# A change to a kernel

A Trainium2 kernel in raw Bass. Each change is traced through the code before it is run; then its result is given, and at the end why.

## The kernel

This version passes the check below. Parts that the changes do not touch are left out, as marked.

~~~python
from contextlib import ExitStack
import numpy as np
import concourse.bass as bass
from concourse import mybir
F32 = mybir.dt.float32
BF16 = mybir.dt.bfloat16
I32 = mybir.dt.int32
U8 = mybir.dt.uint8
ALU = mybir.AluOpType
ACT = mybir.ActivationFunctionType
X_AXIS = mybir.AxisListType.X
P = 128
SEQUENCES, TOKENS, WIDTH = 16, 128, 256
KB = WIDTH // P
STREAMS = 4
ROUNDS = SEQUENCES // STREAMS
PAIRS = STREAMS // 2
BOTH = [(2 * p, 2 * p + 1) for p in range(PAIRS)]
# ... lines 19 to 21 left out
WARM_Z, WARM_T, WARM_O, WARM_R = (4, 2, 2, 2), {"0": 14, "1": 6, "1f": 6, "2": 6, "3": 6}, 10, (0, 0, 4, 0)
# ... lines 23 to 54 left out
    out, at = {}, 0
# ... lines 56 to 62 left out
    def __init__(self, jobs, slots):
        self.place, self.uses = {}, [0] * slots
        for n, job in enumerate(jobs):
            assert job not in self.place, job
            self.uses[n % slots] += 1
            self.place[job] = (n % slots, self.uses[n % slots])
def each(*names):
    return [(name, s) for name in names for s in range(STREAMS)]
def pairwise(*names):
    return [(name, s) for pair in BOTH for name in names for s in pair]
def units(groups):
    return [(s, g) for s in range(STREAMS) for g in range(groups)]
TAGS = ["0", "0f", "1", "1f", "2", "2f", "3", "3f"]
def program(nc, A):
    BETWEEN = {"1": {7: [("1 out", 0)], 8: [("1 out", 1)]}, "1f": {8: [("1f out", 0)], 9: [("1f out", 1)]},
               "3": {12: [("3 out", 0)], 13: [("3 out", 1)]}}
    TURNED_BETWEEN = {"1": {6: [("1 o", s, a) for s in BOTH[0] for a in range(2)]}, "1f": {7: [("1f o", s) for s in BOTH[0]]},
                      "3": {11: [("3 o", s) for s in BOTH[0]]}}
    def attn(layer, groups, per=1):
        order = units(groups)
        return [job for t in range(2, len(order) + 2)
                for job in [(f"{layer} av",) + order[t - 2] + (a,) for a in range(per)] + BETWEEN.get(layer, {}).get(t, [])]
    def narrow_attn(layer, groups):
        order = units(groups)
        return [job for t in range(2, len(order) + 3)
                for job in ([(f"{layer} av",) + order[t - 2]] if t < len(order) + 2 else [])
                + ([(f"{layer} ao",) + order[t - 3]] if t >= 3 else []) + BETWEEN.get(layer, {}).get(t, [])]
    def turns_of(layer, groups):
        order = units(groups)
        return [job for t in range(1, len(order) + 1)
# ... lines 93 to 106 stand in the diff
        [("0 s",) + u for u in units(2)] + [("1 q",) + u for u in units(2)] + [("1 s",) + u for u in units(2)]
        + each("1f rows") + [("1f s",) + u for u in units(2)] + [("1f gu",) + u for u in units(2)]
        + [("2 s",) + u for u in units(1)] + [("3 s",) + u for u in units(4)] + each("3f h"))
    turn_jobs = (
        turns_of("0", 2) + each("0f onehot")
        + [("1 q",) + u + (a,) for u in units(2) for a in range(2)]
        + turns_of("1", 2) + [("1 o", s, a) for s in BOTH[1] for a in range(2)]
        + each("1f qk") + turns_of("1f", 2) + later("1f o") + each("1f h")
        + [("1f m",) + u for u in units(2)]
        + [("2 t",) + u + (0,) for u in units(1)] + turns_of("3", 4) + later("3 o"))
    general, score, turn = (Ring(jobs, 2) for jobs in (general_jobs, score_jobs, turn_jobs))
    powers = [(n, p) for n in ["0", "0f", "1", "1f", "1f h", "2", "2f", "3", "3f"] for p in range(PAIRS)]
    normalised = [(n, s) for n in TAGS for s in range(STREAMS)]
    biased = [(n, s) for n in ["0", "1f", "2f", "3"] for s in range(STREAMS)]
    weighted_rows = [(n, s) for n in ["1f z", "1f h"] for s in range(STREAMS)]
    act_reads = [("1 q",) + u for u in units(2)] + each("1f rows")
    attention = [(tag, s, g) for tag, groups in (("0", 2), ("1", 2), ("1f", 2), ("2", 1), ("3", 4))
                 for s, g in units(groups)]
    prob_jobs = [(tag, s, g, a) for tag, s, g in attention for a in range(1 if tag == "2" else 2)]
    with ExitStack() as ctx:
        def sb(name, cols, dt=F32):
            return ctx.enter_context(nc.sbuf_tensor(name, [P, cols], dt))
        def sem(name):
            return ctx.enter_context(nc.semaphore(name))
        const = sb("const", width(CONST_NAMES))
        C = columns(const, CONST_NAMES)
        at_kT = width(CONST_NAMES[:[n for n, _ in CONST_NAMES].index("cos_kT")])
        cos_sin_kT = const[:, at_kT:at_kT + 2 * P]
        constb = sb("constb", 2 * P, BF16)
        ident_b, causal_b = constb[:, 0:P], constb[:, P:2 * P]
        rows = sb("rows", width(ROW_NAMES))
        R = columns(rows, ROW_NAMES)
# ... lines 139 to 155 left out
        zT = per_stream("zT", WIDTH)
# ... lines 157 to 168 left out
        var_eps, rstd = sb("var_eps", 4 * PAIRS), sb("rstd", 4 * PAIRS)
        square_sum = sb("square_sum", STREAMS)
        small = sb("small", (6 * 8 + 3) * STREAMS)
        largest, less_gate = sb("largest", STREAMS), sb("less_gate", STREAMS)
        squares = sb("squares", 64 * STREAMS)
        expert_w = sb("expert_w", EXPERTS * STREAMS)
        seg_i, keep_i, pad_i = sb("seg_i", STREAMS, I32), sb("keep_i", STREAMS * P, U8), sb("pad_i", STREAMS * P, I32)
        seg_f, seg_lo = sb("seg_f", STREAMS), sb("seg_lo", STREAMS)
        valid = sb("valid", STREAMS)
        above, below = sb("above", STREAMS * P), sb("below", STREAMS * P)
        mask1, mask2, mask3 = (per_stream(n, P, BF16) for n in ("mask1", "mask2", "mask3"))
        shifted = sb("shifted", 2 * GROUP * P)
        probs = sb("probs", 4 * 4 * P)
        narrow_out = sb("narrow_out", 2 * GROUP * SLOT)
        peak = sb("peak", 2 * GROUP)
        inverse = sb("inverse", 2 * GROUP)
        q_rows, q_swap = shifted, probs
        tiny = sb("tiny", 10)
        score_psum = [ctx.enter_context(nc.psum_tensor(f"score_psum{i}", [P, 1024], F32)) for i in range(2)]
        turn_psum = [ctx.enter_context(nc.psum_tensor(f"turn_psum{i}", [P, 512], F32)) for i in range(2)]
        general_psum = [ctx.enter_context(nc.psum_tensor(f"general_psum{i}", [P, 512], F32)) for i in range(2)]
        for ring, name, banks in ((score, "score", score_psum), (turn, "turn", turn_psum), (general, "general", general_psum)):
            ring.banks = banks
            ring.filled = [sem(f"{name}_filled{i}") for i in range(2)]
            ring.emptied = [sem(f"{name}_emptied{i}") for i in range(2)]
        loaded = {n: sem(f"{n}_loaded") for n in
                  ["w0", "w0f", "w1", "w1f", "wm", "w2f", "w3", "w3f", "const", "constb", "rows", "prep"]}
        x_loaded, cx_loaded, cxT_loaded = ([sem(f"{n}_loaded{s}") for s in range(STREAMS)] for n in ("x", "cx", "cxT"))
        masks_loaded, x_stored = sem("masks_loaded"), sem("x_stored")
        prep_filled, prep_steps, prep_done = sem("prep_filled"), sem("prep_steps"), sem("prep_done")
        vec_steps = sem("vec_steps")
# ... lines 200 to 205 stand in the diff
        gates_in, gates_exp = sem("gates_in"), sem("gates_exp")
        z_squared, h_squared = sem("z_squared"), sem("h_squared")
        onehot_ready = sem("onehot_ready")
        rows_ready = sem("rows_ready")
        router_exp = sem("router_exp")
        tanh_done = sem("tanh_done")
        x_free = sem("x_free")
        keys_copied, keys_turned = sem("keys_copied"), sem("keys_turned")
        keys_ready = sem("keys_ready")
        relu_squared = sem("relu_squared")
        mask_steps, masks_ready = sem("mask_steps"), sem("masks_ready")
        ones_ready, holds = sem("ones_ready"), sem("holds")
        def count(r, events, *event):
            return r * len(events) + events.index(event) + 1
        def nth(r, s):
            return r * STREAMS + s + 1
        waited = {}
        def wait_slot(eng, semaphore, r, uses, k):
            if waited.get((eng, semaphore.name), 0) < k:
                waited[eng, semaphore.name] = k
                eng.wait_ge(semaphore, r * uses + k)
        def filled(eng, ring, r, *job):
            slot, k = ring.place[job]
            wait_slot(eng, ring.filled[slot], r, ring.uses[slot], k)
            return ring.banks[slot]
        def hold(eng):
            eng.sem_inc(holds, 1)
        def free(eng, ring, r, *job):
            slot, k = ring.place[job]
            wait_slot(eng, ring.emptied[slot], r, ring.uses[slot], k)
# ... lines 236 to 279 left out
        def _(sp):
# ... lines 281 to 305 left out
            def store(r):
                for s in range(STREAMS):
                    moved(sp, general, r, "3f out", s)
                    hold(sp)
# ... lines 310 to 317 left out
            with sp.Fori(0, ROUNDS - 1) as r:
                sp.wait_ge(masks_ready, r + 1)
                hold(sp)
                sp.wait_ge(z_ready, count(r, normalised, "0f", STREAMS - 1))
                hold(sp)
# ... lines 323 to 325 left out
                for s in (STREAMS - 1, STREAMS - 2):
                    filled(sp, general, r, "2 av", s, 0, 0)
                    hold(sp)
                for s in range(STREAMS):
                    load_rows(s, bass.ds(r * STREAMS + (STREAMS + s), 1))
                for s in range(STREAMS):
                    filled(sp, general, r, "3 k", s)
                    hold(sp)
# ... lines 334 to 338 left out
        def _(pool):
# ... lines 340 to 353 left out
            def power(r, name, n=2):
                for p in range(PAIRS):
                    pool.wait_ge(power_in, count(r, powers, name, p))
                    nc.gpsimd.tensor_tensor(rstd[:, 4 * p:4 * p + n], var_eps[:, 4 * p:4 * p + n], minus_half[:, 0:n],
                                            ALU.pow).then_inc(power_out, 1)
            def add_bias(r, tag, tile, bias, done=x_biased):
                for s in range(STREAMS):
                    pool.wait_ge(z_ready, count(r, normalised, tag, s))
                    nc.gpsimd.tensor_tensor(tile[s][:, :], tile[s][:, :], bias, ALU.add).then_inc(done, 1)
            with pool.Fori(0, ROUNDS) as r:
                power(r, "0")
                pool.wait_ge(masks_loaded, r * 48 + 48)
                hold(pool)
                nc.gpsimd.tensor_copy(seg_f[:, :], seg_i[:, :]).then_inc(mask_steps, 1)
                pool.wait_ge(mask_steps, r * 3 + 1)
                hold(pool)
                nc.gpsimd.tensor_scalar(seg_lo[:, :], seg_f[:, :], float(LOOKBACK), None, ALU.subtract)
                for s in range(STREAMS):
                    own = slice(s * P, s * P + P)
                    nc.gpsimd.tensor_scalar(above[:, own], C["key"], seg_f[:, s:s + 1], MASKED, ALU.is_gt, ALU.mult)
                    nc.gpsimd.tensor_scalar(mask2[s][:, :], keep_i[:, own], 1.0, -MASKED, ALU.subtract, ALU.mult)
                    ins = nc.gpsimd.tensor_scalar(mask3[s][:, :], pad_i[:, own], 0.0, MASKED, ALU.is_equal, ALU.mult)
                ins.then_inc(mask_steps, 1)
                pool.wait_ge(mask_steps, r * 3 + 2)
                hold(pool)
                for s in range(STREAMS):
                    own = slice(s * P, s * P + P)
                    ins = nc.gpsimd.tensor_scalar(below[:, own], C["key"], seg_lo[:, s:s + 1], MASKED, ALU.is_lt, ALU.mult)
                ins.then_inc(mask_steps, 1)
                for s in range(STREAMS):
                    nc.gpsimd.tensor_tensor(mask3[s][:, :], mask3[s][:, :], causal_b, ALU.add)
                pool.wait_ge(mask_steps, r * 3 + 3)
                for s in range(STREAMS):
                    own = slice(s * P, s * P + P)
                    ins = nc.gpsimd.tensor_tensor(mask1[s][:, :], above[:, own], below[:, own], ALU.add)
                ins.then_inc(masks_ready, 1)
                add_bias(r, "0", x_in, R["b_v"], x_in_biased)
                for s in range(STREAMS):
                    pool.wait_ge(x_in_biased, nth(r, s))
# ... lines 393 to 398 stand in the diff
                    nc.gpsimd.tensor_tensor(both, both, cos_sin_kT[KVC:P, :], ALU.mult).then_inc(keys_turned, 1)
                    pool.wait_ge(keys_turned, nth(r, s))
                    nc.gpsimd.tensor_tensor(kcT[s][KVC:P, :], both[:, 0:P], both[:, P:2 * P], ALU.add).then_inc(keys_ready, 1)
                pool.wait_ge(keys_ready, nth(r, STREAMS - 1))
                hold(pool)
                power(r, "1")
                power(r, "1f", 4)
                power(r, "1f h")
                for s in range(STREAMS):
                    moved(pool, general, r, "1f out", s)
                    nc.gpsimd.tensor_tensor(x[s][:, :], x[s][:, :], hres[s][:, :], ALU.add).then_inc(x_biased, 1)
                power(r, "2")
                power(r, "2f")
                add_bias(r, "2f", x, R["bias2"])
                power(r, "3")
                add_bias(r, "3", x, R["b_o"])
                power(r, "3f")
        @block.scalar
        def _(act):
            for name in ("const", "w0"):
                act.wait_ge(loaded[name], 16)
            act.wait_ge(prep_done, 4)
            def copy_out(r, ring, job, out, source=lambda bank: bank[:, :]):
                bank = filled(act, ring, r, *job)
                nc.scalar.activation(out, source(bank), ACT.Copy).then_inc(emptied(ring, *job), 1)
            def turned(r, name, streams=range(STREAMS)):
                for s in streams:
                    copy_out(r, general, (name, s), zT[s][:, :], lambda bank: bank[:, 0:WIDTH])
            def biased_blocks(r, name, out, func, bias):
                for s in range(STREAMS):
                    bank = filled(act, general, r, name, s)
# ... lines 430 to 463 left out
            with act.Fori(0, ROUNDS) as r:
# ... lines 465 to 483 left out
                for s in range(STREAMS):
                    act.wait_ge(z_ready, count(r, normalised, "0f", s))
# ... lines 486 to 497 left out
                for pair in BOTH:
# ... lines 499 to 520 left out
                exponentials(r, "1", 2, float((HD1 + ROPE) ** -0.5), narrow=False, between=[(5, lambda: outputs1(BOTH[0]))])
                outputs1(BOTH[1])
                for pair in BOTH:
# ... lines 524 to 547 left out
                exponentials(r, "1f", 2, (2 * RD) ** -0.5, between=[(6, lambda: heads_turned("1f o", BOTH[0]))])
                square_h(BOTH[0])
                heads_turned("1f o", BOTH[1])
                square_h(BOTH[1])
# ... lines 552 to 575 left out
                for pair in BOTH:
# ... lines 577 to 579 left out
                exponentials(r, "3", 4, HD3 ** -0.5, between=[(10, lambda: heads_turned("3 o", BOTH[0]))])
                heads_turned("3 o", BOTH[1])
                for pair in BOTH:
# ... lines 583 to 587 left out
        def _(vec):
# ... lines 589 to 604 left out
            for i, (w, tmp) in enumerate(((W3F["fc"], probs[:, 0:KB * FF3]), (W3F["proj"], probs[:, 0:FB3 * WIDTH]))):
                prep(V.scalar_tensor_tensor(out=tmp, in0=w, scalar=-1.0, in1=w, op0=ALU.mult, op1=ALU.max))
                prep(V.tensor_reduce(total[:, i:i + 1], tmp, X_AXIS, ALU.add))
# ... lines 608 to 612 left out
            prep(V.tensor_reduce(alpha, heads(tmp, KB), X_AXIS, ALU.add))
            prep(V.tensor_scalar(alpha, alpha, 1.0 / WIDTH, None, ALU.mult))
            prep(V.tensor_scalar(tmp, w, 0.0, 2.0, ALU.is_ge, ALU.mult))
            for b in range(KB):
                own = slice(b * WIDTH, (b + 1) * WIDTH)
                ins = V.tensor_scalar(tmp[:, own], tmp[:, own], -1.0, alpha[:, b:b + 1], ALU.add, ALU.mult)
            prep(ins)
            prep(V.tensor_tensor(tmp, tmp, w, ALU.subtract))
            prep(V.tensor_tensor(w, tmp, w, ALU.add))
# ... lines 622 to 628 left out
            for i, w in enumerate((W3F["fc"], W3F["proj"])):
# ... lines 630 to 633 left out
                prep(V.tensor_tensor(w, w, tmp, ALU.add))
# ... lines 635 to 662 left out
            def step(key, ins):
                steps[0] += 1
                marks[key if isinstance(key, tuple) else (key,)] = steps[0]
                ins.then_inc(vec_steps, 1)
            def after(r, *key):
                vec.wait_ge(vec_steps, r * STEPS + marks[key])
# ... lines 669 to 671 left out
            def z_of(r, tag, source, s):
                vec.wait_ge(power_out, count(r, powers, tag, s // 2))
                V.tensor_scalar(z[s][:, :], source[s][:, :], mean_var[:, 2 * s:2 * s + 1], root(s), ALU.subtract, ALU.mult)\
                    .then_inc(z_ready, 1)
            def by_pairs(*stages, last=None, part=None):
                if part:
                    for stage in (stages if part[1] == "first" else (last,)):
                        for s in BOTH[part[0]]:
                            stage(s)
                    return
                for p in range(PAIRS + 1):
# ... lines 683 to 686 left out
                    if p and last:
                        for s in (2 * p - 2, 2 * p - 1):
                            last(s)
# ... lines 690 to 693 left out
            def normalise(r, tag, source, made=None, before=(), also=None, finish=None, while_asked=None, part=None):
# ... lines 695 to 698 left out
                def mean_of(s):
                    after(r, "stats", tag, s)
                    hold(vec)
                    step(("mean", tag, s), V.bn_aggr(mean_var[:, 2 * s:2 * s + 2], stats[s][:, :]))
                def ask(s):
                    if s % 2:
                        after(r, "mean", tag, s)
# ... lines 706 to 709 left out
                        V.tensor_scalar(var_eps[:, at:at + 2], variances, EPS, None, ALU.add).then_inc(power_in, 1)
                by_pairs(*before, stats_of, mean_of, ask, *([while_asked] if while_asked else []), last=finish or (lambda s: z_of(r, tag, source, s)),
# ... lines 712 to 714 left out
            def update(r, job, bias=None):
                def stage(s):
                    bank = filled(vec, general, r, job, s)
                    if bias is not None:
                        vec.wait_ge(x_biased, count(r, biased, bias, s))
                    V.tensor_tensor(x[s][:, :], x[s][:, :], bank[:, 0:WIDTH], ALU.add).then_inc(emptied(general, job, s), 1)
# ... lines 721 to 723 left out
            def soften(r, tag, s, g, n):
# ... lines 725 to 732 left out
                after(r, "peak", tag, s, g)
                V.tensor_tensor(heads(shifted[:, slot * 1024:slot * 1024 + n * P], n), heads(bank[:, 0:n * P], n),
                                spread(top, P), ALU.subtract).then_inc(emptied(score, *job), 1)
            def divide(r, tag, s, g, a, n, cols, out):
# ... lines 737 to 742 left out
                after(r, "inverse", tag, s, g, a)
                out(result[:, :, 0:cols], inv).then_inc(emptied(general, *job), 1)
            def divide_narrow(r, tag, s, g, out):
# ... lines 746 to 751 left out
                after(r, "inverse", tag, s, g)
# ... lines 753 to 770 left out
                V.tensor_tensor(target, turning, repeat(cosine, n), ALU.mult)
                V.tensor_tensor(tmp[:, :, 0:half], turning[:, :, half:width], repeat(sine[:, 0:half], n), ALU.mult)
                V.tensor_tensor(tmp[:, :, half:width], turning[:, :, 0:half], repeat(sine[:, half:width], n), ALU.mult)\
                    .then_inc(slot_free, 1)
            with vec.Fori(0, ROUNDS) as r:
                steps[0] = 0
                for s in range(STREAMS):
                    vec.wait_ge(x_loaded[s], r * 16 + 16)
                normalise(r, "0", x_in)
                for s in KEYS_BY_VECTOR:
                    bank = filled(vec, general, r, "0 k", s)
                    out = big[s][:, 0:4 * P].rearrange("p (b e k) -> p b e k", b=KB, e=2)
                    for b in range(KB):
                        for e, mask in enumerate(("even", "odd")):
                            ins = V.tensor_scalar(out[:, b, e, :], bank[:, b * P:b * P + P], W0["b_k"][:, b:b + 1], C[mask],
                                                  ALU.add, ALU.mult)
                    ins.then_inc(emptied(general, "0 k", s), 1)
                vec.wait_ge(masks_loaded, r * 48 + 48)
                V.tensor_reduce(valid[:, :], heads(keep_i[:, :], STREAMS), X_AXIS, ALU.max)
                def divide_small(tag):
                    return lambda s, g: divide_narrow(r, tag, s, g, heads_out[s][:, 0:WIDTH].rearrange(
                        "p (c h j) -> p c h j", c=KB, h=GROUP)[:, :, 4 * g:4 * g + 4, :])
                def plus_attention(s):
                    if s == 0:
                        vec.wait_ge(x_free, r + 1)
                    moved(vec, general, r, "0 ao", s, 1)
                    vec.wait_ge(x_biased, count(r, biased, "0", s))
                    step(("x0", s), V.tensor_tensor(x[s][:, :], x_in[s][:, :], heads_out[s][:, 0:WIDTH], ALU.add))
                def finish0(pair, which):
                    normalise(r, "0f", x, lambda s: after(r, "x0", s), [plus_attention], part=(pair, which))
                attend(r, "0", 2, GROUP, divide_small("0"), after_normal=[(7, lambda: finish0(0, "first")), (8, lambda: finish0(0, "last"))])
# ... lines 802 to 810 stand in the diff
                        step("diff", ins)
                    ins = V.scalar_tensor_tensor(out=cell(0)[:, s * 8:s * 8 + 8], in0=bank[:, P:P + N_SEL], scalar=-2.0,
                                                 in1=sel_const[:, P:P + N_SEL], op0=ALU.mult, op1=ALU.add)
                    ins.then_inc(emptied(general, "0f sel", s), 1)
                after(r, "diff")
                chosen, lora = heads(sel[:, :], STREAMS)[:, :, 0:64], heads(sel[:, :], STREAMS)[:, :, 64:P]
                step("square", V.tensor_tensor(heads(squares[:, :], STREAMS), chosen, chosen, ALU.mult))
                all_moved(vec, general, r, [("0f sel", s) for s in range(STREAMS)])
                vec.wait_ge(z_squared, nth(r, STREAMS - 1))
                step("length", V.tensor_tensor(of_each(0), of_each(0), spread(square_sum[:, :], N_SEL), ALU.add))
                after(r, "square")
                step("content", V.tensor_reduce(cell(1), heads(squares[:, :], STREAMS * N_SEL), X_AXIS, ALU.add))
                after(r, "length")
                step("1/length", V.reciprocal(cell(0), cell(0)))
                after(r, "1/length")
                step("ratio", V.tensor_tensor(cell(1), cell(1), cell(0), ALU.mult))
                after(r, "ratio")
                step("score", V.tensor_tensor(of_each(1), of_each(1), repeat(R["center"], STREAMS), ALU.subtract))
                after(r, "score")
                V.tensor_tensor(of_each(2), of_each(1), repeat(R["slope"], STREAMS), ALU.mult).then_inc(gates_in, 1)
                vec.wait_ge(gates_exp, r + 1)
                step("1+exp", V.tensor_scalar(cell(3), cell(3), 1.0, None, ALU.add))
                after(r, "1+exp")
                step("gate", V.reciprocal(cell(3), cell(3)))
                after(r, "gate")
                step("largest", V.tensor_reduce(largest[:, :], of_each(3), X_AXIS, ALU.max))
                after(r, "largest")
                step("-gate", V.tensor_scalar(less_gate[:, :], largest[:, :], -1.0, None, ALU.mult))
                step("are largest", V.tensor_tensor(of_each(4), of_each(3), spread(largest[:, :], N_SEL), ALU.is_ge))
                after(r, "are largest")
                step("candidates", V.tensor_tensor(of_each(4), of_each(4), repeat(C["falling"], STREAMS), ALU.mult))
                after(r, "candidates")
                step("first", V.tensor_reduce(lone(0), of_each(4), X_AXIS, ALU.max))
                after(r, "first")
                step("which", V.tensor_tensor(heads(onehot[:, :], STREAMS)[:, :, 64:72], of_each(4), spread(lone(0), N_SEL), ALU.is_equal))
                after(r, "which")
                for s in range(STREAMS):
                    V.tensor_tensor(heads(onehot[:, s * P:s * P + 64], N_SEL), heads(lora[:, s, :], N_SEL),
                                    spread(onehot[:, s * P + 64:s * P + 72], LORA), ALU.mult).then_inc(onehot_ready, 1)
                after(r, "-gate")
                def gated(s):
                    bank = filled(vec, general, r, "0f mod", s)
                    after(r, "x+(1-gate)z", s)
# ... lines 854 to 860 stand in the diff
                for i, (s, g) in enumerate(units(2)):
                    slot = score.place[("1 q", s, g)][0]
                    bank = filled(vec, score, r, "1 q", s, g)
                    vec.wait_ge(act_read, count(r, act_reads, "1 q", s, g))
                    rope = heads(q_rows[:, slot * 1024:(slot + 1) * 1024], GROUP)[:, :, KVC:P]
                    tmp = heads(q_swap[:, slot * 512:(slot + 1) * 512], GROUP)
                    rotate(r, rope, heads(bank[:, :], GROUP)[:, :, KVC:P], C["cos_q"], C["sin_q"], GROUP, ROPE, tmp,
                           emptied(score, "1 q", s, g))
                    moved(vec, score, r, "1 q", s, g)
                    V.tensor_tensor(rope, rope, tmp, ALU.add).then_inc(q_rotated, 1)
                def divide1(s, g):
                    for a in range(2):
                        at = g * 1024 + a * 4 * KVC
                        out = heads(big[s][:, at:at + 4 * KVC], 4)
                        divide(r, "1", s, g, a, 4, KVC, lambda result, inv: V.tensor_tensor(out, result, spread(inv, KVC), ALU.mult))
                def second_root(p, variances):
                    V.tensor_scalar(var_eps[:, 4 * p + 2:4 * p + 4], variances, 1.0 + EPS, EPS * EPS, ALU.mult, ALU.add)
                def weighted(s):
                    after(r, "mean", "1f", s)
                    step(("weighted", s), V.scalar_tensor_tensor(out=hrow[s][:, :], in0=x[s][:, :], scalar=mean_var[:, 2 * s:2 * s + 1],
                                                                 in1=R["ln1"], op0=ALU.subtract, op1=ALU.mult))
                def both_rows(s):
                    vec.wait_ge(power_out, count(r, powers, "1f", s // 2))
                    after(r, "weighted", s)
                    V.tensor_scalar(hrow[s][:, :], hrow[s][:, :], root(s, 1), None, ALU.mult).then_inc(rows_ready, 1)
                    z_of(r, "1f", x, s)
                def finish1(pair, which):
                    normalise(r, "1f", x, from_slot(r, "1 out"), (), second_root, both_rows, weighted, part=(pair, which))
                update1 = update(r, "1 out")
                attend(r, "1", 2, GROUP, divide1, behind=2, between=[(8, lambda: update1(0)), (9, lambda: update1(1))],
                       after_normal=[(9, lambda: finish1(0, "first"))])
                update1(2)
                finish1(0, "last")
                update1(3)
                finish1(1, "first")
                finish1(1, "last")
                for s in range(STREAMS):
                    bank = filled(vec, score, r, "1f rows", s)
                    vec.wait_ge(act_read, count(r, act_reads, "1f rows", s))
# ... lines 900 to 904 left out
                    V.tensor_tensor(rope, rope, tmp, ALU.add).then_inc(qk_ready, 1)
                def residual(s):
                    bank = filled(vec, general, r, "1f out", s)
                    V.tensor_tensor(hres[s][:, :], z[s][:, :], bank[:, 0:WIDTH], ALU.add).then_inc(emptied(general, "1f out", s), 1)
                def ask_h(s):
                    if s % 2:
                        vec.wait_ge(h_squared, nth(r, s))
                        V.tensor_scalar(var_eps[:, 2 * s - 2:2 * s], square_sum[:, s - 1:s + 1], 1.0 / WIDTH, EPS, ALU.mult, ALU.add)\
                            .then_inc(power_in, 1)
                def h_rows(s):
                    vec.wait_ge(power_out, count(r, powers, "1f h", s // 2))
# ... lines 916 to 927 left out
                for s in range(STREAMS):
                    bank = filled(vec, general, r, "1f router", s)
                    V.tensor_tensor(cell(0)[:, s * 8:s * 8 + 8], bank[:, 0:8], R["router_b"], ALU.add).then_inc(emptied(general, "1f router", s), 1)
                vec.wait_ge(router_exp, r + 1)
                step("1+exp r", V.tensor_scalar(cell(1), cell(1), 1.0, None, ALU.add))
                after(r, "1+exp r")
                step("probability", V.reciprocal(cell(1), cell(1)))
                after(r, "probability")
                def take(name, source, best, target):
                    step(name + " best", V.tensor_reduce(best, source, X_AXIS, ALU.max))
                    after(r, name + " best")
                    step(name + " are", V.tensor_tensor(of_each(2, N), source, spread(best, N), ALU.is_ge))
                    after(r, name + " are")
                    step(name + " candidates", V.tensor_tensor(of_each(2, N), of_each(2, N), repeat(C["falling"][:, 0:N], STREAMS), ALU.mult))
                    after(r, name + " candidates")
                    step(name + " first", V.tensor_reduce(lone(0), of_each(2, N), X_AXIS, ALU.max))
                    after(r, name + " first")
                    step(name, V.tensor_tensor(target, of_each(2, N), spread(lone(0), N), ALU.is_equal))
                    after(r, name)
                take("one", of_each(1, N), lone(1), of_each(3, N))
                step("without one", V.scalar_tensor_tensor(out=of_each(4, N), in0=of_each(3, N), scalar=-2.0, in1=of_each(1, N),
                                                           op0=ALU.mult, op1=ALU.add))
                after(r, "without one")
                take("two", of_each(4, N), lone(2), of_each(5, N))
                step("both", V.tensor_tensor(of_each(5, N), of_each(5, N), of_each(3, N), ALU.add))
                step("sum", V.tensor_tensor(lone(1), lone(1), lone(2), ALU.add))
                after(r, "sum")
                step("1/sum", V.reciprocal(lone(1), lone(1)))
                after(r, "1/sum")
                step("scaled", V.tensor_scalar(lone(1), lone(1), 0.5 / EXPERT_SCALE, None, ALU.mult))
                step("chosen", V.tensor_tensor(of_each(5, N), of_each(5, N), of_each(1, N), ALU.mult))
                after(r, "chosen")
                step("expert weights", V.tensor_tensor(heads(expert_w[:, :], STREAMS)[:, :, 1:8], of_each(5, N), spread(lone(1), N), ALU.mult))
                update1f = update(r, "1f moe", "1f")
                def finish1f(pair, which):
                    normalise(r, "2", x, from_slot(r, "1f moe"), part=(pair, which))
                for u, (s, g) in enumerate(units(2)):
                    job = ("1f gu", s, g)
                    slot = score.place[job][0]
                    bank = filled(vec, score, r, *job)
                    vec.wait_ge(tanh_done, count(r, units(2), s, g))
                    gu = bank[:, :].rearrange("p (e u n) -> p e u n", e=4, u=2)
                    th = heads(q_rows[:, slot * 1024:slot * 1024 + 512], 4)
                    ga = heads(q_rows[:, slot * 1024 + 512:slot * 1024 + 1024], 4)
                    step(("silu", s, g), V.scalar_tensor_tensor(out=ga, in0=th, scalar=1.0, in1=gu[:, :, 0, :],
                                                                op0=ALU.add, op1=ALU.mult))
                    after(r, "expert weights")
                    after(r, "silu", s, g)
                    for e in range(4):
                        ins = V.scalar_tensor_tensor(
                            out=big[s][:, (4 * g + e) * INNER:(4 * g + e + 1) * INNER], in0=ga[:, e, :],
                            scalar=expert_w[:, s * EXPERTS + 4 * g + e:s * EXPERTS + 4 * g + e + 1], in1=gu[:, e, 1, :], op0=ALU.mult, op1=ALU.mult)
# ... lines 980 to 988 stand in the diff
                def divide2(s, g):
                    def out(result, inv):
                        step(("kept inverse", s), V.tensor_tensor(inv, inv, valid[:, s:s + 1], ALU.mult))
                        after(r, "kept inverse", s)
                        return V.scalar_tensor_tensor(out=x[s][:, :], in0=result[:, 0, :], scalar=inv, in1=x[s][:, :],
                                                      op0=ALU.mult, op1=ALU.add)
                    divide(r, "2", s, g, 0, 1, WIDTH, out)
                attend(r, "2", 1, 1, divide2, behind=2)
                normalise(r, "2f", x, from_slot(r, "2 av", 0, 0))
                update_and_norm(r, "2f out", "2f", "3")
                def divide3(s, g):
                    divide_narrow(r, "3", s, g, heads_out[s][:, g * GROUP * HD3:(g + 1) * GROUP * HD3].rearrange(
                        "p (c h j) -> p c h j", c=2, h=HPG))
                update3 = update(r, "3 out", "3")
                def finish3(pair, which):
                    normalise(r, "3f", x, from_slot(r, "3 out"), part=(pair, which))
                attend(r, "3", 4, GROUP, divide3, between=[(13, lambda: update3(0)), (14, lambda: update3(1))],
                       after_normal=[(14, lambda: finish3(0, "first")), (15, lambda: finish3(0, "last"))])
                update3(2)
                update3(3)
                finish3(1, "first")
                finish3(1, "last")
                for s in range(STREAMS):
                    moved(vec, score, r, "3f h", s)
                    V.tensor_tensor(big[s][:, 1024:1024 + FF3], big[s][:, 0:FF3], big[s][:, 0:FF3], ALU.mult).then_inc(relu_squared, 1)
                by_pairs(update(r, "3f out"))
                assert steps[0] < STEPS, steps[0]
                vec.sem_inc(vec_steps, STEPS - steps[0])
        @block.tensor
        def _(pe):
# ... lines 1019 to 1075 left out
            def turn_z(r, name, tag, streams=range(STREAMS), warm=WARM_Z):
                for s in streams:
                    bank = job(general, r, name, s)
                    stay_warm(bank, warm[s])
                    pe.wait_ge(z_ready, count(r, normalised, tag, s))
                    done(turn_rows(bank, z[s]), general, name, s)
            def masked(bank, mask, n, last=False):
                return T.matmul(bank, ident_b, repeat(mask[:, :], n), start=True, stop=last)
# ... lines 1084 to 1146 left out
            with pe.Fori(0, ROUNDS) as r:
# ... lines 1148 to 1156 left out
                turn_z(r, "0 zT", "0", warm=(0, 0, 0, 0))
# ... lines 1158 to 1190 left out
                for pair in BOTH:
                    turn_z(r, "0f zT", "0f", pair)
# ... lines 1193 to 1205 left out
                for s in range(STREAMS):
# ... lines 1207 to 1209 left out
                    pe.wait_ge(onehot_ready, nth(r, s))
# ... lines 1211 to 1215 left out
                for pair in BOTH:
                    turn_z(r, "1 zT", "1", pair)
# ... lines 1218 to 1241 left out
                def scores1(s, g, bank):
                    if g == 0:
                        moved(pe, turn, r, "1 q", s, 1, 1)
                        pe.wait_ge(keys_ready, nth(r, s))
# ... lines 1246 to 1269 left out
                attend(r, "1", 2, GROUP, scores1, lambda s: values1[s][:, 0:KVC + 1], KVC + 1,
                       between=[(6, lambda: turn_outputs1(BOTH[0])), (7, lambda: output1(0)), (8, lambda: output1(1))])
                turn_outputs1(BOTH[1])
                for s in BOTH[1]:
                    output1(s)
                pe.wait_ge(loaded["w1f"], 16)
                for pair in BOTH:
                    for s in pair:
                        bank = job(general, r, "1f zT", s)
                        stay_warm(bank, WARM_R[s])
                        pe.wait_ge(rows_ready, count(r, weighted_rows, "1f z", s))
# ... lines 1281 to 1292 left out
                for s in range(STREAMS):
                    bank = job(turn, r, "1f qk", s)
                    pe.wait_ge(qk_ready, nth(r, s))
# ... lines 1296 to 1305 left out
                attend_narrow(r, "1f", 2, small_scores("1f", tB, causal_b), small_place, between=[
                    (7, lambda: turn_heads("1f o", "1f ao", 2, BOTH[0])),
                    (8, lambda: output("1f out", "1f o", W1F["o"], 0)), (9, lambda: output("1f out", "1f o", W1F["o"], 1))])
                turn_heads("1f o", "1f ao", 2, BOTH[1])
                for s in BOTH[1]:
                    output("1f out", "1f o", W1F["o"], s)
                for s in range(STREAMS):
                    bank = job(turn, r, "1f h", s)
                    pe.wait_ge(rows_ready, count(r, weighted_rows, "1f h", s))
                    done(turn_rows(bank, hrow[s]), turn, "1f h", s)
                for s in range(STREAMS):
                    bank = job(general, r, "1f router", s)
                    moved(pe, turn, r, "1f h", s)
                    done(rows_out(bank[:, 0:EXPERTS], zT[s], W1F["router"], EXPERTS), general, "1f router", s)
                pe.wait_ge(loaded["wm"], 16)
                order = units(2)
                for t in range(len(order) + 2):
                    if t < len(order):
                        s, g = order[t]
                        bank = job(score, r, "1f gu", s, g)
                        for q in range(2):
                            ins = rows_out(bank[:, q * 512:(q + 1) * 512], zT[s], WM["gate_up"], EXPERTS * 2 * INNER,
                                           at=g * 1024 + q * 512)
                        done(ins, score, "1f gu", s, g)
                    if 1 <= t <= len(order):
                        s, g = order[t - 1]
                        bank = job(turn, r, "1f m", s, g)
                        moved(pe, score, r, "1f gu", s, g)
                        done(turn_rows(bank, big[s][:, g * 512:(g + 1) * 512], 4), turn, "1f m", s, g)
                    if t >= 2:
                        s, g = order[t - 2]
                        if g == 1:
                            if s == STREAMS - 1:
# ... lines 1339 to 1349 stand in the diff
                    masked(bank[:, 0:P], mask2[s], 1)
                    for b in range(KB):
                        ins = T.matmul(bank[:, 0:P], zT[s][:, b * P:b * P + P], cxT[s][:, b * P:b * P + P], start=False, stop=(b == KB - 1))
                    return ins
                attend(r, "2", 1, 1, scores2, lambda s: cx[s][:, 0:WIDTH + 1], WIDTH + 1, turns=1)
                keys3_in(r, (0, 1))
                for pair in BOTH:
                    turn_z(r, "2f zT", "2f", pair)
                    for s in pair:
                        bank = job(general, r, "2f out", s)
                        moved(pe, general, r, "2f zT", s)
                        done(rows_out(bank[:, 0:WIDTH], zT[s], w2f, WIDTH), general, "2f out", s)
                keys3_in(r, (2, 3))
                for pair in BOTH:
                    turn_z(r, "3 zT", "3", pair)
                    for s in pair:
                        bank = job(general, r, "3 q", s)
                        moved(pe, general, r, "3 zT", s)
                        done(blocks_out(bank, W3["q"], WIDTH, zT[s]), general, "3 q", s)
                def scores3(s, g, bank):
                    if g == 0:
                        all_moved(pe, general, r, [("3 k", s), ("3 v", s), ("3 q", s)])
                    for q in range(2):
                        b, row = (2 * g + q) // 4, 32 * ((2 * g + q) % 4)
                        masked(bank[:, q * 512:(q + 1) * 512], mask3[s], 4)
                        ins = T.matmul(bank[:, q * 512:(q + 1) * 512], zT[s][row:row + 32, b * P:b * P + P],
                                       big[s][row:row + 32, b * 512:(b + 1) * 512], start=False, stop=True)
                    return ins
                attend_narrow(r, "3", 4, scores3, lambda g, i: (2 * g + i // HPG, i // HPG, i % HPG), between=[
                    (11, lambda: turn_heads("3 o", "3 ao", 4, BOTH[0])),
                    (12, lambda: output("3 out", "3 o", W3["o"], 0)), (13, lambda: output("3 out", "3 o", W3["o"], 1))])
                turn_heads("3 o", "3 ao", 4, BOTH[1])
                for s in BOTH[1]:
                    output("3 out", "3 o", W3["o"], s)
                for pair in BOTH:
                    turn_z(r, "3f zT", "3f", pair)
# ... lines 1386 to 1389 left out
                for s in range(STREAMS):
                    bank = job(general, r, "3f out", s)
                    pe.wait_ge(relu_squared, nth(r, s))
# ... lines 1393 to 1402 left out
def pad_rows(w, at=0):
# ... lines 1404 to 1426 left out
    I = {k: np.asarray(v) for k, v in inputs.items()}
# ... lines 1428 to 1485 left out
    data = {f"in_{n}": np.ascontiguousarray(arrays[n]) for n, _, _ in INPUT_SHAPES}
# ... lines 1487 to 1489 left out
~~~

## The check

Each version is built for the chip and then run in the instruction-level simulator with its race detector on. The run must end, and the outputs must be finite and agree with the reference within bounds. A version can fail by a data race, a semaphore race, a deadlock, NaN or inf, wrong values, a read of memory that it has not written, or a refusal by the build. The simulator fills memory that was never written with NaN and refuses most reads of bytes that still belong to an earlier tile.

## Change 1, to the kernel above

~~~diff
--- before.py
+++ after.py
@@ -93,14 +93,14 @@
                 for job in [(f"{layer} t",) + order[t - 1] + (a,) for a in range(2)] + TURNED_BETWEEN.get(layer, {}).get(t, [])]
     def later(name):
         return [(name, s) for s in BOTH[1]]
-    moe_jobs = each("1f moe")[:-1] + each("3 v") + each("1f moe")[-1:]
+    moe_jobs = each("1f moe")[:-1] + each("3 v") + [("2 zT", s) for s in BOTH[0]] + each("1f moe")[-1:]
     keys3 = each("3 k")
     general_jobs = (
         each("0 sup", "0 k", "0 v", "0 zT", "0 ref", "0 q", "0 ref rows") + narrow_attn("0", 2)
         + pairwise("0f zT", "0f sel") + each("1 k", "1 kv", "0f mod")
         + pairwise("1 zT", "1 qc") + attn("1", 2, 2) + later("1 out")
         + pairwise("1f zT", "1f kq") + narrow_attn("1f", 2) + later("1f out") + each("1f router") + moe_jobs
-        + each("2 zT") + attn("2", 1) + keys3[:2] + pairwise("2f zT", "2f out") + keys3[2:]
+        + later("2 zT") + attn("2", 1) + keys3[:2] + pairwise("2f zT", "2f out") + keys3[2:]
         + pairwise("3 zT", "3 q") + narrow_attn("3", 4) + later("3 out")
         + each("3f zT", "3f out"))
     score_jobs = (
@@ -200,6 +200,7 @@
         power_in, power_out = sem("power_in"), sem("power_out")
         z_ready = sem("z_ready")
         x_in_biased = sem("x_in_biased")
+        z_added = sem("z_added")
         x_biased = sem("x_biased")
         act_read = sem("act_read")
         q_rotated, qk_ready = sem("q_rotated"), sem("qk_ready")
@@ -393,6 +394,11 @@
                     moved(pool, general, r, "0 ref rows", s)
                     nc.gpsimd.tensor_tensor(x_in[s][:, :], x_in[s][:, :], z[s][:, :], ALU.add).then_inc(x_biased, 1)
                 power(r, "0f")
+                for s in range(STREAMS):
+                    pool.wait_ge(z_ready, count(r, normalised, "0f", s))
+                    nc.gpsimd.tensor_tensor(x[s][:, :], x[s][:, :], z[s][:, :], ALU.add).then_inc(z_added, 1)
+                pool.wait_ge(z_added, nth(r, STREAMS - 1))
+                hold(pool)
                 for s in range(STREAMS):
                     pool.wait_ge(keys_copied, nth(r, s))
                     both = tB[s][KVC:P, :]
@@ -802,9 +808,6 @@
                 finish0(1, "first")
                 finish0(1, "last")
                 for s in range(STREAMS):
-                    vec.wait_ge(z_ready, count(r, normalised, "0f", s))
-                    step(("x+z", s), V.tensor_tensor(x[s][:, :], x[s][:, :], z[s][:, :], ALU.add))
-                for s in range(STREAMS):
                     bank = filled(vec, general, r, "0f sel", s)
                     ins = V.tensor_tensor(sel[:, s * P:(s + 1) * P], bank[:, 0:P], sel_const[:, 0:P], ALU.subtract)
                     if s == STREAMS - 1:
@@ -854,7 +857,7 @@
                     V.scalar_tensor_tensor(out=x[s][:, :], in0=bank[:, 0:WIDTH], scalar=largest[:, s:s + 1], in1=x[s][:, :],
                                            op0=ALU.mult, op1=ALU.add).then_inc(emptied(general, "0f mod", s), 1)
                 for s in range(STREAMS):
-                    after(r, "x+z", s)
+                    vec.wait_ge(z_added, nth(r, s))
                     step(("x+(1-gate)z", s), V.scalar_tensor_tensor(out=x[s][:, :], in0=z[s][:, :], scalar=less_gate[:, s:s + 1],
                                                                     in1=x[s][:, :], op0=ALU.mult, op1=ALU.add))
                 normalise(r, "1", x, from_slot(r, "0f mod"), [gated])
@@ -980,9 +983,9 @@
                     ins.then_inc(emptied(score, *job), 1)
                     if u in (3, 5):
                         update1f((u - 3) // 2)
-                finish1f(0, "first")
+                    if u in (5, 6):
+                        finish1f(0, "first" if u == 5 else "last")
                 update1f(2)
-                finish1f(0, "last")
                 update1f(3)
                 finish1f(1, "first")
                 finish1f(1, "last")
@@ -1339,11 +1342,12 @@
                                 pe.wait_ge(loaded["w3"], 16)
                                 for i in range(STREAMS):
                                     done(rows_out(job(general, r, "3 v", i)[:, 0:G3 * HD3], cxT[i], W3["v"], G3 * HD3), general, "3 v", i)
+                                turn_z(r, "2 zT", "2", BOTH[0])
                             bank = job(general, r, "1f moe", s)
                             for half in range(2):
                                 moved(pe, turn, r, "1f m", s, half)
                             done(rows_out(bank[:, 0:WIDTH], big[s][:, 1024:2048], WM["down"], WIDTH, EXPERTS), general, "1f moe", s)
-                turn_z(r, "2 zT", "2")
+                turn_z(r, "2 zT", "2", BOTH[1])
                 def scores2(s, g, bank):
                     moved(pe, general, r, "2 zT", s)
                     pe.wait_ge(cx_loaded[s], r * 16 + 16)
~~~

### Trace

1. Hunks in order.
   - Job lists: `moe_jobs` takes `("2 zT", 0)` and `("2 zT", 1)` before the last "1f moe"; `general_jobs` keeps `later("2 zT")`. This touches the general ring (2 slots, semaphores `general_filled/emptied`).
   - New semaphore `z_added`.
   - Pool: after `power(r, "0f")`, four adds `x[s] += z[s]`, each incrementing `z_added`, then a wait and a hold.
   - Vector: the `z_ready` waits and the steps `("x+z", s)` go.
   - Vector: `after(r, "x+z", s)` becomes `vec.wait_ge(z_added, nth(r, s))`.
   - Vector MoE loop: `finish1f(0, "first")` moves to the end of u=5, `"last"` to the end of u=6.
   - PE: `turn_z(r, "2 zT", "2", BOTH[0])` moves before moe 3; `BOTH[1]` stays after it.

2. Ring slots. Let moe0 sit in slot a. The old run is moe0 a, moe1 b, moe2 a, 3v0 b, 3v1 a, 3v2 b, 3v3 a, moe3 b, 2zT0 a, 2zT1 b, 2zT2 a, 2zT3 b. The new run is identical up to 3v3 a, then 2zT0 b, 2zT1 a, moe3 b, 2zT2 a, 2zT3 b. Both have twelve jobs, so "2 av" starts in slot a either way and `uses` is unchanged. No job appears twice, so `assert job not in self.place` holds.

3. Does PE issue in that order? At t=3, 5, 7 and 9 the loop makes moe 0, 1, 2 and 3, since `order[t - 2]` has g=1 there. At t=9, s=3: first 3v 0..3, then `turn_z` for 0 and 1, then `job(general, r, "1f moe", s)`. After the loop come 2 and 3. This matches the list exactly. The warm tuple is indexed by stream, `warm[s]`, so splitting the call shifts nothing.

4. Can PE at t=9 hang on `z_ready` for "2", streams 0 and 1? Vector must reach u=6 and `z_of`. `update1f(0)` at u=3 needs moe0 (PE t=3); `update1f(1)` at u=5 needs moe1 (PE t=5). At t=5 PE also does "1f m" for unit 4, which needs Vector only through u=4. So u=5 completes before PE needs unit 5's result at t=6.
   - "first" at u=5 then runs stats, mean and ask for streams 0 and 1 and increments `power_in` for ("2", pair 0).
   - Pool's next stage is `power(r, "2")` after its four "1f out" adds. `update1f` itself waits for `x_biased` "1f" of streams 0 and 1; the remaining adds depend on "1f out", earlier than any MoE job.
   - Vector at u=6 needs gu (3,0). PE fills it at t=6, after unit 4 has emptied that slot, and its tanh comes from ACT. Then "last" waits `power_out` pair 0 and increments `z_ready` twice.
   - Nothing here needs moe3. No cycle on the Vector side.

5. Now moe3 in slot b needs 2zT0 emptied. PE also needs 3v1 in slot a after moe2 is emptied by `update1f(2)`: Vector runs it after u=7, which needs gu (3,1), filled at t=7. That holds. 2zT0 follows 3v2 and 2zT1 follows 3v3. The copies of "2 zT" and "3 v" lie in left-out ScalarE lines; the printed helper is `turned`, which walks streams 0 to 3. In the earlier order, 2zT0 was issued after moe3, and moe3 waited for "1f m" (3,0) and (3,1), so those copies had to precede the 2zT copies already. The 3v copies likewise. Streams 0 and 1 come before 2 and 3 in `turned`, so ScalarE empties 2zT0 and 2zT1 without moe3 unless a left-out wait intervenes. No printed line shows one. After that moe3 issues, `update1f(3)` runs, and "2" for pair 1 follows. The chain closes.

6. Do semaphore counts stay unambiguous? `emptied[b]` rises by ScalarE for 2zT0, then by Vector for moe3; PE fills moe3 only after waiting for the first, so the increments are ordered. `wait_slot` keeps a monotone maximum per engine and semaphore; the places of the jobs that Vector and ScalarE empty here still rise in their own program order (Vector moe2 then moe3, ScalarE 3v then 2zT). `z_ready` has only Vector incrementing, and for "2" it does so in order 0, 1, 2, 3, as `normalised` counts. `power_in` for "2" is pair 0 then pair 1, as `powers` counts.

7. Early writes at u=5 and u=6. Who still reads z[0], z[1]? `residual` read them for hres before the router; Vector waited for `x_biased` "1f", which followed hres. PE's transposes of the earlier z fed jobs long completed. rstd columns of pair 0 were last read by `h_rows`, on Vector before this `power_in`. x[0] and x[1] are normalised after `from_slot(r, "1f moe")` waits. The steps take marks in trace order, so `after` lookups stay valid.

8. Early write to zT[0], zT[1] by the 2zT copy: the readers are the router and gu for units 0 to 3, issued at t≤3. The copy waits on `filled` of a PE job from t=9. The Trainium skill states that matmuls start and complete in program order, so those reads are over. gu of units 4 to 7 reads only zT[2] and zT[3], whose copies still come after moe3. moe3 itself reads big[3], not zT.

9. Pool add. Its predecessor on x[s] is Vector's "x0" step and the 0f statistics and `z_of` reads. `pool.wait_ge(z_ready, count(r, normalised, "0f", s))` is met only when `z_of` for s completes, which itself followed `after(r, "x0", s)` and the mean steps. For r=0, s=0 the target is 5; for s=3 it is 8; for r=1, s=0 it is 32+5=37. z[s] is finished and x[s] is idle. ScalarE's square and PE's transpose only need z read access. Both operands are SBUF tiles, already combined by Pool in `x_in[s] ... z[s]`, so PSUM is not touched.

10. Does the later Vector use wait properly? `x+(1-gate)z` reads both x[s] and z[s] after `z_added` ≥ 4r+s+1. Pool increments that four times a round, in order s=0..3, and waits for 4r+4 itself before going on. The removed Vector wait on `z_ready` is covered transitively: Pool's add waited for it. Between, Vector writes only sel, cells, squares, valid-like buffers and onehot, never x or z. The next z write, `z_of` "1", follows the `z_added` waits, so Pool's read of z is finished. `gated` follows `after(r, "x+(1-gate)z", s)`.

11. Could the Pool stall starve something? The adds stand before `keys_copied`. They need "0f" z of all streams, which needs `power_out` "0f", already served just above. `keys_ready` is wanted by `scores1`, later than "0f" z. Vector's sel and gate work needs nothing from Pool. SP's wait on `z_ready` "0f" ahead of the next round's loads protects x_in, which the new add does not touch.

12. Removed steps: four fewer per round, and `vec.sem_inc(vec_steps, STEPS - steps[0])` makes up the total. The only printed user of ("x+z", s) was replaced.

13. Weighing: no fault is found. The riskiest new access is Pool's write to x[s], closed by the `z_ready` wait before and `z_added` after. The riskiest order is moe3 behind 2zT0, closed by `z_ready` from u=6 and the stream order in `turned`, with ScalarE's exact lines left out. The forecast is a pass.

Verdict before the run: it passes the check (chance of passing: 84 in 100).

### Result

The version passed the check.

## Why change 1 passed

A near version failed with a data race:

~~~text
RaceCondition: Serialization hazard (Pool instruction with Q7 core 4 reading SBUF partitions 64-79 then Pool instruction with Q7 core 0 reading SBUF partitions 64-79): the earlier instruction is Pool instruction #66 and engine Pool is only synchronized with Pool instructions through #62 when the current instruction issues; two Q7 cores both reading, or both writing, the same 16 SBUF partitions at the same time can corrupt data and hang the Pool engine (seen on trn2 hardware). Make the Pool engine wait for the earlier instruction's completion before it issues the current one.
Earlier instruction:
[cut]
~~~

From that version to this one:

~~~diff
--- before.py
+++ after.py
@@ -398,4 +398,6 @@
                     pool.wait_ge(z_ready, count(r, normalised, "0f", s))
                     nc.gpsimd.tensor_tensor(x[s][:, :], x[s][:, :], z[s][:, :], ALU.add).then_inc(z_added, 1)
+                pool.wait_ge(z_added, nth(r, STREAMS - 1))
+                hold(pool)
                 for s in range(STREAMS):
                     pool.wait_ge(keys_copied, nth(r, s))
~~~

The easiest place to break is on Pool itself, between the new adds and the key rotation after them. Each add covers `x[s][:, :]` and `z[s][:, :]`, all partitions. The next compute works on `tB[s][KVC:P, :]`, a partition range that starts higher.

With cores counted from the operand's start, core 4 reads partitions 64-79 in an add. Core 0 reads the same 64-79 in an instruction that starts at 64. The value of `KVC` is not printed, but the message's partitions fit 64.

The Trainium skill's GPSIMD page says consecutive Pool instructions are not a barrier between Q7 cores. The rule that two cores must not both read the same 16 partitions at once comes from the message.

In the near version, the message has Pool synchronized only through #62 when a later instruction follows #66. The cut text names no lines, but #66 is likely the last of the four adds and the later one likely the first key multiply. The wait on `keys_copied` did not cover it.

This version puts `pool.wait_ge(z_added, nth(r, STREAMS - 1))` between them. The target is 4r+4, so all four adds have completed first. Before the change these four adds ran on Vector, and `power(r, "0f")` stood directly ahead of the rotation on Pool. No run on a chip is shown.

The trace in hindsight. The forecast was right, but the trace never tested the hazard that the near version met. Steps 9 and 10 ordered Pool's adds against Vector. Step 10 noted only that Pool "waits for 4r+4 itself before going on", without asking why, and step 13 named the `x[s]` write as the riskiest access.

Step 9 is false in "already combined by Pool in `x_in[s] ... z[s]`": that line adds z[s] to x_in[s], not to x[s]. Step 10 is loose in "Vector writes only sel, cells, squares, valid-like buffers and onehot": it does not name `largest` and `less_gate`, which Vector writes there. Its "never x or z" holds, as to z, only for the stream being added: Pool may add streams 0 and 1 while Vector, in `finish0(1, "last")`, still writes z of streams 2 and 3.

Steps 5 and 6 rested partly on left-out ScalarE lines for the "2 zT" and "3 v" copies. The pass settles, for the simulator, that the new ring order neither deadlocks nor races.

To carry over. When whole-tile Pool work is moved directly ahead of Pool work whose operands start at a higher partition, check that Pool waits for the completion of the earlier instructions, even where both only read.
